# A change to a kernel

A Trainium2 kernel in raw Bass. Each change is traced through the code before it is run; then its result is given, and at the end why.

## The inputs

From the reference program:

~~~python
kernel_name = 'mk_adaln_ffn_d2_seqx_r4_870a35'
~~~

The reference program's inputs, by name, type and shape:

~~~text
x: float32 [4, 512, 512]
fside_BxSxS_0: float32 [4, 512, 512]
cond_512: float32 [4, 128]
L0_cond_w: float32 [512]
L0_cond_u: float32 [512]
L0_ffn_gate_w: float32 [16, 512]
L0_ffn_w1: float32 [16, 352, 512]
L0_ffn_w2: float32 [16, 512, 352]
L0_ffn_w3: float32 [16, 352, 512]
L0_ffn_sw1: float32 [704, 512]
L0_ffn_sw2: float32 [512, 704]
L0_ffn_sw3: float32 [704, 512]
L1_cond_w: float32 [512]
L1_cond_u: float32 [512]
L1_ffn_w1: float32 [2048, 512]
L1_ffn_b1: float32 [2048]
L1_ffn_ln_g: float32 [2048]
L1_ffn_ln_b: float32 [2048]
L1_ffn_w2: float32 [512, 2048]
L1_ffn_b2: float32 [512]
~~~

## The kernel

This version passes the check below. Parts that the changes do not touch are left out, as marked.

~~~python
from contextlib import ExitStack
import concourse.bass as bass
from concourse import mybir
P = 128
F32 = mybir.dt.float32
F32R = mybir.dt.float32r
BF16 = mybir.dt.bfloat16
I32 = mybir.dt.int32
ALU = mybir.AluOpType
ACT = mybir.ActivationFunctionType
AX_X = mybir.AxisListType.X
B, T, C = 4, 512, 512
CK = C // P
TT = T // P
NT = B * TT
E, TOPK = 16, 2
F = 352
FT = 3
SF = 704
SFT = 6
INNER = 2048
IK = INNER // P
NBLK = (B * T * TOPK + E * (P - 1)) // P
# ... lines 24 to 26 left out
ROUND = 12582912.0
EPS = 1e-5
def ds(i, n=1):
    return bass.ds(i, n)
def f32(ap):
    return ap.bitcast(F32)
def build(nc, xT, kT, x, cond, wu, gate, sw13, sw2, w13, w2, w1p, w2p, b1, lng, lnb, b2, out,
          xslots, yslots, yshared, upto=5):
    with ExitStack() as ctx:
        base = nc.sbuf_base
        base += -base % 64
# ... lines 38 to 44 stand in the diff
        def size(shape, dt):
            n = 2 if dt == BF16 else 4
            for s in shape[1:]:
                n *= s
            return n
        def place(offset, tensors):
            got = []
            for name, shape, dt in tensors:
                got.append(at(name, shape, dt, offset))
                offset += size(shape, dt) + (-size(shape, dt) % 64)
            return got, offset
        def keep(name, shape, dt):
            return at(name, shape, dt, region(size(shape, dt)))
        ident = keep("ident", [P, P], F32)
        ident_b = keep("ident_b", [P, P], BF16)
# ... lines 60 to 72 stand in the diff
        A = region(2 * 4 * (2 * CK * SF + SFT * C))
        Bx = region(2 * 2 * CK * T * 4)
        Ch = region(2 * SFT * T * 4)
        D = region(NT * C * 4)
        W = region(40960)
        Y = region(2 * C * 4)
        assert top[0] <= nc.sbuf_usable_end, (top[0], nc.sbuf_usable_end)
        ratio = at("ratio", [P, B * CK, T], F32, Bx)
        (w1q, w2q), _ = place(W, [("w1q", [P, NPIECE, PIECE], BF16), ("w2q", [P, NPIECE, PIECE], BF16)])
# ... lines 82 to 92 left out
        def wait(eng, sem, value):
            if type(value) is not int or value > 0:
                eng.wait_ge(sem, value)
        class Sems:
            def __init__(self, ctx_, tag):
                self.ctx, self.tag, self.made = ctx_, tag, {}
            def __getitem__(self, name):
                if name not in self.made:
                    self.made[name] = self.ctx.enter_context(nc.semaphore(f"{self.tag}_{name}"))
# ... lines 102 to 109 stand in the diff
            def _(sp):
                sp.dma_start(cond_sb[:], cond).then_inc(s["small_in"], 16)
                sp.dma_start(wu_sb[:], wu).then_inc(s["small_in"], 16)
            @block.gpsimd
            def _(pool):
                pool.memset(ones[:], 1.0).then_inc(s["tables"], 1)
                pool.memset(ident[:], 0.0).then_inc(s["tables"], 1)
                pool.wait_ge(s["tables"], 2)
                pool.affine_select(out=ident[:], in_=ident[:], compare_op=ALU.not_equal, fill=1.0, base=0,
                                   pattern=[[-1, P]], channel_multiplier=1).then_inc(s["tables"], 1)
                pool.wait_ge(s["tables"], 3)
                pool.tensor_copy(ident_b[:], ident[:]).then_inc(s["tables"], 1)
            @block.tensor
            def _(pe):
                pe.wait_ge(s["small_in"], 32)
                pe.wait_ge(s["tables"], 1)
                pe.matmul(ps_c[:, 0:B], ones[:], cond_sb[:], start=True, stop=True).then_inc(s["cond_sum"], 1)
            @block.scalar
            def _(act):
                act.wait_ge(s["small_in"], 32)
                wv = wu_sb[:].rearrange("p (l k) c -> p l k c", k=2)[:, :, 0, :]
                act.activation(ea[:], wv, ACT.Exp).then_inc(s["exp_w"], 1)
                act.wait_ge(s["exp_w"], 1)
                act.activation(ea[:], ea[:], ACT.Exp, scale=-1.0).then_inc(s["exp_w"], 1)
                act.wait_ge(s["cond_sum"], 1)
                act.activation(tf[:], ps_c[:, 0:B], ACT.Exp, scale=-1.0).then_inc(s["exp_s"], 1)
            @block.vector
            def _(dve):
                dve.wait_ge(s["exp_s"], 1)
                dve.tensor_scalar(tf[:], tf[:], 1.0, None, ALU.add).then_inc(s["tf"], 1)
                dve.wait_ge(s["tf"], 1)
                dve.reciprocal(tf[:], tf[:]).then_inc(s["tf"], 1)
                dve.wait_ge(s["tf"], 2)
                dve.tensor_scalar(dfac[:], tf[:], 0.5, 0.5, ALU.mult, ALU.add).then_inc(s["tf"], 1)
                dve.tensor_scalar(ofac[:], tf[:], 0.2, 0.8, ALU.mult, ALU.add).then_inc(s["tf"], 1)
# ... lines 145 to 151 left out
        def wkv(layer, s, bufs):
            k_in, x_in, ev, uv, fw, bw, mixed = bufs
# ... lines 154 to 183 left out
            def prep_pool(pool, b, c):
                p, u = c % 2, CK * b + c
                pool.wait_ge(s["ek_ready"], u + 1)
                pool.tensor_tensor(ev[:, p, 0], ev[:, p, 1], k_in[:, p], ALU.mult).then_inc(s["ev_ready"], 1)
                pool.wait_ge(s["eu_ready"], u + 1)
                pool.tensor_tensor(uv[:, p, 0], uv[:, p, 1], k_in[:, p], ALU.mult).then_inc(s["uv_ready"], 1)
            def mix_dve(dve, b, c, first):
# ... lines 191 to 207 left out
                dve.tensor_tensor(fw[:], fw[:], uv[:, p], ALU.add).then_inc(s["step"], 1)
                dve.wait_ge(s["step"], steps * u + 6)
                if with_x:
                    dve.wait_ge(s["ex"], 2 * u + 2)
                    dve.scalar_tensor_tensor(out=fw[:, 1], in0=fw[:, 1], scalar=1e-8, in1=x_in[:, p],
                                             op0=ALU.max, op1=ALU.mult).then_inc(s["step"], 1)
                else:
                    dve.tensor_scalar(fw[:, 1], fw[:, 1], 1e-8, None, ALU.max).then_inc(s["step"], 1)
                dve.wait_ge(s["step"], steps * u + 7)
                dve.reciprocal(fw[:, 1], fw[:, 1]).then_inc(s["step"], 1)
                dve.wait_ge(s["step"], steps * u + 8)
                if not first:
# ... lines 220 to 226 stand in the diff
            return
        tok = at("tok", [P, NT, C], F32, D)
        with ExitStack() as st:
            s = Sems(st, "m")
            bufs = wkv_buffers("0", W)
            load, prep_dve, prep_act, prep_pool, mix_dve = wkv(0, s, bufs)
            mixed = bufs[-1]
            (s13h, s13l, s2h, s2l), _ = place(A, [
# ... lines 235 to 244 left out
            ps_t = st.enter_context(nc.psum_tensor("ps_t", [P, TT, P], F32))
            ps_l = st.enter_context(nc.psum_tensor("ps_l", [P, 512], F32))
            ps_u = st.enter_context(nc.psum_tensor("ps_u", [P, 2, 2, T], F32))
            ps_y = st.enter_context(nc.psum_tensor("ps_y", [P, 2, C], F32))
# ... lines 249 to 251 left out
            for f in range(SFT):
                rows = min(P, SF - f * P)
# ... lines 254 to 287 left out
            def _(pool):
# ... lines 289 to 300 left out
                for c in range(CK):
                    if c + 1 < CK:
                        prep_pool(pool, 0, c + 1)
                    for n in range(cut[c], cut[c + 1]):
                        _, hi, lo, rows, cols = pieces[n]
# ... lines 306 to 320 left out
            def _(act):
# ... lines 322 to 345 left out
                for c in range(CK):
                    if c + 1 < CK:
                        prep_act(act, 0, c + 1)
                    for n in range(cut[c], cut[c + 1]):
                        _, hi, _, rows, cols = pieces[n]
# ... lines 351 to 410 left out
            def _(pe):
                def turn(b, c, first_unit, first_batch):
# ... lines 413 to 417 left out
                    for t in range(TT):
                        last = pe.transpose(ps_t[:, t], m[:, t * P:(t + 1) * P], ident[:])
# ... lines 420 to 422 left out
                    for t in range(TT):
                        last = pe.matmul(ps_lg[:, t], m[:, t * P:(t + 1) * P], gate_sb[:, c], start=(c == 0 and t == 0),
# ... lines 425 to 427 left out
                def up(b, f, first):
                    n = SFT * b + f
                    r = rows_of(f)
                    if f % 2 == 0 and not first:
                        pe.wait_ge(s["hidden"], n)
                    if f == 0:
                        pe.wait_ge(s["x_lo"], CK * (b + 1))
                    for w in range(2):
                        for c in range(CK):
                            hi, lo = s13h[:, w, c, f * P:f * P + r], s13l[:, w, c, f * P:f * P + r]
                            rh = xh[:, ds(b % 2), c].rearrange("p a t -> p (a t)")
                            rl = xl[:, ds(b % 2), c].rearrange("p a t -> p (a t)")
                            for i, (l_, r_) in enumerate(((hi, rh), (hi, rl), (lo, rh))):
                                last = pe.matmul(ps_u[0:r, f % 2, w], l_, r_, start=(c == 0 and i == 0),
                                                 stop=(c == CK - 1 and i == 2))
                    last.then_inc(s["up_done"], 1)
                def down(b, t, first):
                    y = TT * b + t
                    if not first:
                        pe.wait_ge(s["y_evicted"], y - 1)
                    if t == 0:
                        pe.wait_ge(s["h_lo"], SFT * (b + 1))
                    for f in range(SFT):
                        r = rows_of(f)
                        hi, lo = hh[0:r, f, t * P:(t + 1) * P], hl[0:r, f, t * P:(t + 1) * P]
                        for i, (l_, r_) in enumerate(((hi, s2h[0:r, f]), (hi, s2l[0:r, f]), (lo, s2h[0:r, f]))):
                            last = pe.matmul(ps_y[:, t % 2], l_, r_, start=(f == 0 and i == 0),
                                             stop=(f == SFT - 1 and i == 2))
                    last.then_inc(s["down_done"], 1)
# ... lines 457 to 478 left out
        with ExitStack() as st:
            s = Sems(st, "r")
            NW = 2 * NPIECE
            (raw,), _ = place(A, [("raw", [P, NW, PIECE], F32)])
            tables, end = place(Ch, [
                ("below", [P, P], BF16), ("ones_b", [P, P], BF16), ("mask", [P, NT, E], BF16),
                ("index16", [P, E], F32), ("full", [P, NT], F32), ("block_no", [1, NBLK + 1], F32),
                ("top", [P, NT], F32), ("cand", [P, NT, E], F32), ("chosen", [P, TOPK, NT, E], F32),
# ... lines 487 to 498 stand in the diff
            block = st.enter_context(nc.Block())
            @block.sync
            def _(sp):
# ... lines 502 to 504 left out
            def _(pool):
                pool.memset(ones_b[:], 1.0).then_inc(s["tables"], 1)
                pool.wait_ge(s["tables"], 1)
                pool.affine_select(out=below[:], in_=ones_b[:], compare_op=ALU.is_gt, fill=0.0, base=0,
                                   pattern=[[1, P]], channel_multiplier=-1).then_inc(s["tables"], 1)
                pool.iota(index16[:], pattern=[[1, E]], base=-E, channel_multiplier=0,
                          allow_small_or_imprecise_dtypes=True).then_inc(s["tables"], 1)
                pool.iota(full[:], pattern=[[P, NT]], base=0, channel_multiplier=0,
                          allow_small_or_imprecise_dtypes=True).then_inc(s["tables"], 1)
                pool.iota(block_no[:], pattern=[[1, NBLK + 1]], base=0, channel_multiplier=0,
                          allow_small_or_imprecise_dtypes=True).then_inc(s["tables"], 1)
# ... lines 516 to 523 left out
            def _(act):
                act.wait_ge(s["centred"], 1)
                act.activation(probs[:], probs[:], ACT.Exp).then_inc(s["exped"], 1)
                for m in range(NW):
# ... lines 528 to 530 left out
                    act.activation(junk2[:], raw[:, m], ACT.Abs,
                                   accum_out=abs_sum[:, m:m + 1]).then_inc(s["abs_summed"], 1)
# ... lines 533 to 537 left out
            def _(pe):
# ... lines 539 to 541 left out
                for t in range(NT - 1):
                    last = pe.matmul(ps_r[:, t + 1:NT], ones_b[:], mask[:, t].unsqueeze(1).to_broadcast([P, NT - 1 - t, E]),
                                     start=False, stop=t == NT - 2, skip_group_check=True)
                for t in range(NT):
                    last = pe.matmul(ps_n[:, 0:E], ones_b[:], mask[:, t], start=t == 0, stop=t == NT - 1)
# ... lines 547 to 550 left out
            def _(dve):
                done = [0]
                def step(ins):
                    ins.then_inc(s["route"], 1)
                    done[0] += 1
                    dve.wait_ge(s["route"], done[0])
# ... lines 557 to 561 left out
                dve.tensor_tensor(probs[:], probs[:], over_experts(top_[:]), ALU.subtract).then_inc(s["centred"], 1)
# ... lines 563 to 566 left out
                dve.wait_ge(s["tables"], 5)
# ... lines 568 to 584 left out
                step(dve.tensor_scalar(first_[:], first_[:], float(P), None, ALU.mult))
                step(dve.tensor_tensor(rank[:], ps_r[:], over_tiles(first_[:]), ALU.add))
                for k in range(TOPK):
                    step(dve.tensor_tensor(cand[:], chosen[:, k], rank[:], ALU.mult))
                    step(dve.tensor_reduce(slotf[:, k], cand[:], AX_X, ALU.add))
                dve.tensor_copy(slot[:], slotf[:]).then_inc(s["slots"], 1)
                step(dve.tensor_tensor(past[:], ends[0:1].unsqueeze(1).to_broadcast([1, NBLK + 1, E]),
                                       block_no[:].unsqueeze(2).to_broadcast([1, NBLK + 1, E]), ALU.is_le))
# ... lines 593 to 603 stand in the diff
                step(dve.reciprocal(winv[:], wscale[:]))
                for m in range(NW):
                    l = m // NPIECE
                    dve.tensor_scalar(raw[:, m], raw[:, m], winv[:, l:l + 1], -1.0, ALU.mult, ALU.max).then_inc(s["scaled"], 1)
                    if m:
                        dve.wait_ge(s["scaled"], m)
                        dve.tensor_scalar(raw[:, m - 1], raw[:, m - 1], 1.0, ROUND, ALU.min, ALU.add).then_inc(s["rounded"], 1)
                dve.wait_ge(s["scaled"], NW)
                dve.tensor_scalar(raw[:, NW - 1], raw[:, NW - 1], 1.0, ROUND, ALU.min, ALU.add).then_inc(s["rounded"], 1)
        if upto < 3:
            return
# ... lines 615 to 620 stand in the diff
                ("wdh", [P, 2, FT, C], F32R), ("wdl", [P, 2, FT, C], F32R)])
            assert end <= Bx
            (rawu, rawd, rows_in, hid, gatev, ah, al, bh, bl, ev, uv, fw, bw), end = place(Ch, [
                ("rawu", [P, CK, 2 * F], F32), ("rawd", [P, FT, C], F32), ("rows_in", [P, 2, C], F32),
                ("hid", [P, FT * P], F32), ("gatev", [P, F], F32),
                ("ah", [P, 2, CK, P], F32R), ("al", [P, 2, CK, P], F32R),
                ("bh", [P, FT, P], F32R), ("bl", [P, FT, P], F32R),
                ("ev1", [P, 2, T], F32),
# ... lines 629 to 635 stand in the diff
            ps_1 = st.enter_context(nc.psum_tensor("ps_1", [P, 512], F32))
            ps_3 = st.enter_context(nc.psum_tensor("ps_3", [P, 512], F32))
            ps_o = st.enter_context(nc.psum_tensor("ps_o", [P, 2, C], F32))
            block = st.enter_context(nc.Block())
            decay1 = decay[:, 1].rearrange("p b c -> p (b c)")
            out1 = unit_out[:].rearrange("p b c -> p (b c)")
# ... lines 642 to 645 left out
            def rows(j):
                return min(P, F - j * P)
            def every_block(eng, body):
# ... lines 649 to 651 left out
                with eng.Fori(1, NBLK // R) as j:
                    for i in range(R):
                        body(R * j + i, i % 2, 2 * j + i // PER, i % PER)
                for i in range(R * (NBLK // R), NBLK):
                    body(i, i % 2, i // PER, i % PER)
            def is_first(i):
# ... lines 658 to 704 stand in the diff
                    if not first:
                        act.wait_ge(s["x_turned"], i - 1)
                    act.dma_start(rows_in[:, p], xslots[ds(i * P, P)]).then_inc(s[f"rows_in{p}"], 16)
                def k_load(u, p, first):
                    if not first:
                        act.wait_ge(s["uv_ready"], u - 1)
                    act.dma_start(k_in[:, p], k_units[ds(u)].rearrange("a p t -> p (a t)")).then_inc(s[f"k_in{p}"], 16)
# ... lines 712 to 716 left out
                def a_hi(i, p, two_before):
                    act.wait_ge(s["x_turned"], i + 1)
                    if two_before:
                        act.wait_ge(s["up_done"], i)
                    act.activation(ah[:, p], ps_x[:], ACT.Copy).then_inc(s["a_hi"], 1)
                def b_hi(i):
                    act.wait_ge(s["h_turned"], i + 1)
                    if not is_first(i):
                        act.wait_ge(s["down_done"], i + 1)
                    act.activation(bh[:], ps_h[:, 0:FT], ACT.Copy).then_inc(s["b_hi"], 1)
                def evict(i, p):
                    act.wait_ge(s["down_done"], i + 2)
                    if type(i) is not int or i >= 2:
                        act.wait_ge(s[f"y_out{p}"], 8 * (i - p))
# ... lines 731 to 749 stand in the diff
                    return (p - part) % 2
# ... lines 751 to 763 stand in the diff
                b_hi(NBLK - 1)
                evict(NBLK - 1, (NBLK - 1) % 2)
                act.wait_ge(s["y_out0"], 16 * ((NBLK + 1) // 2))
                act.wait_ge(s["y_out1"], 16 * (NBLK // 2))
            @block.vector
            def _(dve):
                def a_lo(i, p):
                    dve.wait_ge(s["a_hi"], i + 1)
                    dve.tensor_tensor(al[:, p], ps_x[:], f32(ah[:, p]), ALU.subtract).then_inc(s["a_lo"], 1)
                def b_lo(i):
                    dve.wait_ge(s["b_hi"], i + 1)
                    dve.tensor_tensor(bl[:], ps_h[:, 0:FT], f32(bh[:]), ALU.subtract).then_inc(s["b_lo"], 1)
                def hidden(i):
                    dve.wait_ge(s["silu"], i + 1)
# ... lines 778 to 783 stand in the diff
                    dve.tensor_scalar(ev[:, 1], k_in[:, p], 30.0, None, ALU.min).then_inc(s["clipped"], 1)
                    dve.tensor_scalar(uv[:, 1], k_in[:, p], u1[:, ds(u)], 30.0, ALU.add, ALU.min).then_inc(s["clipped"], 1)
                def scan(u, to, j, back):
                    d = decay1[:, ds(u)].to_broadcast([P, T])
                    o, i_ = (to[:, j, ::-1], ev[:, j, ::-1]) if back else (to[:, j], ev[:, j])
                    dve.tensor_tensor_scan(o, d, i_, 0.0, ALU.mult, ALU.add).then_inc(s["step"], 1)
                def early(u, p, part):
                    if part == 0:
                        dve.wait_ge(s["exped"], 2 * u + 1)
                        dve.tensor_tensor(ev[:, 0], ev[:, 1], k_in[:, p], ALU.mult).then_inc(s["ev_ready"], 1)
# ... lines 794 to 796 left out
                    if part == 1:
                        scan(u, bw, 0, True)
                        dve.wait_ge(s["step"], STEPS * u + 4)
                        dve.scalar_tensor_tensor(out=fw[:, :, 0:T - 1], in0=bw[:, :, 1:T], scalar=decay1[:, ds(u)],
                                                 in1=fw[:, :, 0:T - 1], op0=ALU.mult, op1=ALU.add).then_inc(s["step"], 1)
                    if part == 2:
                        dve.wait_ge(s["step"], STEPS * u + 7)
                        dve.reciprocal(fw[:, 1], fw[:, 1]).then_inc(s["step"], 1)
                def late(u, p, part):
                    if part == 0:
                        scan(u, bw, 1, True)
                    if part == 1:
                        dve.wait_ge(s["exped"], 2 * u + 2)
                        dve.tensor_tensor(uv[:, 0], uv[:, 1], k_in[:, p], ALU.mult).then_inc(s["uv_ready"], 1)
                        dve.wait_ge(s["uv_ready"], u + 1)
                        dve.wait_ge(s["step"], STEPS * u + 5)
                        dve.tensor_tensor(fw[:], fw[:], uv[:], ALU.add).then_inc(s["step"], 1)
                        dve.wait_ge(s["step"], STEPS * u + 6)
                        dve.tensor_scalar(fw[:, 1], fw[:, 1], 1e-8, None, ALU.max).then_inc(s["step"], 1)
                    if part == 2:
                        dve.wait_ge(s["step"], STEPS * u + 8)
                        dve.scalar_tensor_tensor(out=ratio[:, ds(u)].rearrange("p a t -> p (a t)"), in0=fw[:, 0],
                                                 scalar=out1[:, ds(u)], in1=fw[:, 1],
                                                 op0=ALU.mult, op1=ALU.mult).then_inc(s["ratio"], 1)
                        if type(u) is not int or u < NUNIT - 1:
# ... lines 822 to 831 stand in the diff
                    hidden(i)
# ... lines 833 to 845 stand in the diff
                b_lo(NBLK - 1)
                early(NUNIT - 1, (NUNIT - 1) % 2, PER - 1)
                late(NUNIT - 1, (NUNIT - 1) % 2, PER - 1)
            @block.tensor
            def _(pe):
                def turn_x(i, p):
# ... lines 852 to 854 left out
                    for c in range(CK):
                        last = pe.transpose(ps_x[:, c], rows_in[:, p, c * P:(c + 1) * P], ident[:])
                    last.then_inc(s["x_turned"], 1)
                def turn_h(i):
                    pe.wait_ge(s["hidden"], i + 1)
                    if not is_first(i):
                        pe.wait_ge(s["b_lo"], i)
# ... lines 862 to 907 stand in the diff
        assert end <= Bx
        (alpha, quant1, ssq, amax1, half, minus1, consts), _ = place(Y, [
            ("alpha", [P, NT], F32), ("quant1", [P, NT], F32), ("ssq", [P, NT], F32),
            ("amax1", [P, NT], F32), ("half", [P, NT], F32), ("minus1", [P, NT], F32),
            ("consts", [P, 6], F32)])
        with ExitStack() as st:
# ... lines 914 to 919 left out
            ps_r = st.enter_context(nc.psum_tensor("ps_r4", [P, 2, CK, P], F32))
# ... lines 921 to 941 left out
            def _(pe):
                for t in range(NT):
                    wait(pe, s["mixed"], t - 1)
                    for c in range(CK):
                        last = pe.transpose(ps_r[:, t % 2, c], ratio[:, CK * (t // TT) + c, (t % TT) * P:(t % TT + 1) * P], ident[:])
# ... lines 947 to 966 left out
                    dve.tensor_tensor(z1[:, t], sig[:, t % 2], ps_r[:, t % 2].rearrange("p c n -> p (c n)"), ALU.mult).then_inc(s["mixed"], 1)
# ... lines 968 to 996 left out
        with ExitStack() as st:
            s = Sems(st, "f")
            big, end = place(Bx, [
# ... lines 1000 to 1009 left out
            ps_q = st.enter_context(nc.psum_tensor("ps_q", [P, CK, P], BF16))
            ps_i = st.enter_context(nc.psum_tensor("ps_i", [P, INNER], F32))
            ps_k = st.enter_context(nc.psum_tensor("ps_k", [P, 2, IK // 2, P], BF16))
            ps_z = st.enter_context(nc.psum_tensor("ps_z", [P, C], F32))
# ... lines 1014 to 1028 left out
                def step(t, p):
                    if there(t - 1):
                        sp.wait_ge(s["out_ready"], 2 * (t - 1) + 2)
                        sp.dma_start(out[ds(t - 1)].rearrange("a p n -> p (a n)"), out_sb[:, 1 - p]).then_inc(s[f"out{1 - p}"], 16)
# ... lines 1033 to 1045 left out
                def step(t, p):
                    def col(v):
                        return v[:, p:p + 1]
                    steps = 5
                    pool.wait_ge(s["gelu"], t + 1)
                    tiny(col(negmu), col(gsum), const(0), ALU.mult, "negmu")
                    pool.wait_ge(s["var"], t + 1)
                    tiny(col(vsum), col(vsum), const(1), ALU.mult, "tiny")
                    pool.wait_ge(s["tiny"], steps * t + 1)
                    tiny(col(vsum), col(vsum), const(2), ALU.add, "tiny")
                    pool.wait_ge(s["tiny"], steps * t + 2)
                    tiny(col(rstd), col(vsum), half[:, 0:1], ALU.pow, "rstd")
                    pool.wait_ge(s["hsq"], t + 1)
                    tiny(col(hsum), col(hsum), const(1), ALU.mult, "tiny")
                    pool.wait_ge(s["tiny"], steps * t + 3)
                    tiny(col(hsum), col(hsum), const(2), ALU.add, "tiny")
                    pool.wait_ge(s["tiny"], steps * t + 4)
                    tiny(col(r2), col(hsum), half[:, 0:1], ALU.pow, "r2")
                    pool.wait_ge(s["peak"], t + 1)
                    tiny(col(inv2), col(m2), minus1[:, 0:1], ALU.pow, "tiny")
                    tiny(col(beta), col(m2), const(3), ALU.mult, "beta")
                    pool.wait_ge(s["tiny"], steps * t + 5)
                    tiny(col(inv2), col(inv2), const(4), ALU.mult, "inv2")
                    pool.wait_ge(s["inv2"], t + 1)
                    tiny(col(quant2), col(r2), col(inv2), ALU.mult, "quant2")
# ... lines 1071 to 1082 left out
                def step(t, p):
                    if there(t + 1):
                        wait(act, s["xq"], t + 1)
                        act.activation(moved1[:], z1[:, ds(t + 1)].rearrange("p a n -> p (a n)"), ACT.Copy, bias=ROUND,
                                       scale=quant1[:, ds(t + 1)]).then_inc(s["moved1"], 1)
                    if there(t):
                        act.wait_ge(s["pre"], t + 1)
                        act.activation(hid5[:, p], pre[:, p], ACT.Tanh, scale=0.5).then_inc(s["tanh"], 1)
                        act.wait_ge(s["silu2"], t + 1)
                        act.activation(hid5[:, p], pre[:, p], ACT.Gelu, scale=0.5, accum_out=gsum[:, p:p + 1]).then_inc(s["gelu"], 1)
                    if there(t - 1):
                        act.wait_ge(s["normed"], t)
                        act.wait_ge(s["var"], t)
                        act.activation(junk[:], hid5[:, 1 - p], ACT.Square, accum_out=hsum[:, 1 - p:2 - p]).then_inc(s["hsq"], 1)
                        act.wait_ge(s["quant2"], t)
                        wait(act, s["hq"], t - 1)
                        act.activation(moved[:], hid5[:, 1 - p], ACT.Copy, bias=ROUND, scale=quant2[:, 1 - p:2 - p]).then_inc(s["moved"], 1)
                    if there(t):
                        act.wait_ge(s["negmu"], t + 1)
                        wait(act, s["hsq"], t)
                        act.activation(junk[:], hid5[:, p], ACT.Square, bias=negmu[:, p:p + 1], accum_out=vsum[:, p:p + 1]).then_inc(s["var"], 1)
                    if there(t - 1):
                        act.wait_ge(s["h_turned"], t)
                        wait(act, s["down_done"], t - 1)
                        act.activation(hqT[:], ps_k[:].rearrange("p a k n -> p (a k) n"), ACT.Copy).then_inc(s["hqT"], 1)
# ... lines 1108 to 1160 left out
            def _(pe):
                def step(t, p):
                    if there(t + 1):
                        pe.wait_ge(s["xq"], t + 2)
                        wait(pe, s["xqT"], t + 1)
                        for c in range(CK):
                            last = pe.transpose(ps_q[:, c], xq[:, c * P:(c + 1) * P], ident_b[:])
                        last.then_inc(s["x_turned"], 1)
                        pe.wait_ge(s["xqT"], t + 2)
                        wait(pe, s["pre"], t + 1)
                        for n in range(INNER // C):
                            for c in range(CK):
                                last = pe.matmul(ps_i[:, n * C:(n + 1) * C], xqT[:, 1 - p, c],
                                                 w1q[:, 2 * c + n // 2, (n % 2) * C:(n % 2 + 1) * C], start=c == 0, stop=c == CK - 1)
                        last.then_inc(s["up_done"], 1)
                    if there(t - 1):
                        pe.wait_ge(s["hq"], t)
                        wait(pe, s["hqT"], t - 1)
                        for k in range(IK):
                            last = pe.transpose(ps_k[:, k // 8, k % 8], hq[:, k * P:(k + 1) * P], ident_b[:])
                        last.then_inc(s["h_turned"], 1)
                        pe.wait_ge(s["hqT"], t)
                        wait(pe, s["out_ready"], 2 * (t - 2) + 1)
                        for k in range(IK):
                            last = pe.matmul(ps_z[:], hqT[:, k], w2q[:, k // 2, (k % 2) * C:(k % 2 + 1) * C],
                                             start=k == 0, stop=k == IK - 1)
                        last.then_inc(s["down_done"], 1)
# ... lines 1188 to 1230 left out
~~~

## The check

Each version is built for the chip and then run in the instruction-level simulator with its race detector on. The run must end, and the outputs must be finite and agree with the reference within bounds. A version can fail by a data race, a semaphore race, a deadlock, NaN or inf, wrong values, a read of memory that it has not written, or a refusal by the build. The simulator fills memory that was never written with NaN and refuses most reads of bytes that still belong to an earlier tile.

## Change 1, to the kernel above

~~~diff
--- before.py
+++ after.py
@@ -38,7 +38,7 @@
         top = [base]
         def region(nbytes):
             at = top[0]
-            top[0] += nbytes + (-nbytes % 64)
+            top[0] += nbytes + (-nbytes % 32)
             return at
         def at(name, shape, dt, offset):
             return nc.alloc_sbuf_tensor_at(name, shape, dt, offset=offset)
@@ -60,13 +60,13 @@
         ones = keep("ones", [P, P], F32)
         decay = keep("decay", [P, 2, B, CK], F32)
         wu_sb = keep("wu_sb", [P, 4, CK], F32)
-        ofac = keep("ofac", [P, B], F32)
         probs = keep("probs", [P, NT, E], F32)
         weight = keep("weight", [P, TOPK, NT], F32)
         slot = keep("slot", [P, TOPK, NT], I32)
         block_expert = keep("block_expert", [1, NBLK + 1], I32)
-        block_buffer = keep("block_buffer", [1, NBLK + 1], I32)
-        last_use = keep("last_use", [1, E], I32)
+        fresh = keep("fresh", [1, NBLK + 1], I32)
+        turn_before = keep("turn_before", [1, NBLK + 1], I32)
+        turn = keep("turn", [1, NBLK + 1], I32)
         unit_out = keep("unit_out", [P, B, CK], F32)
         unit_u = keep("unit_u", [P, B, CK], F32)
         wscale = keep("wscale", [P, 2], F32)
@@ -102,8 +102,9 @@
                 return self.made[name]
         with ExitStack() as st:
             s = Sems(st, "c")
-            (cond_sb, ea, tf, dfac), _ = place(A, [
-                ("cond_sb", [P, B], F32), ("ea", [P, 2, CK], F32), ("tf", [P, B], F32), ("dfac", [P, B], F32)])
+            (cond_sb, ea, tf, dfac, ofac), _ = place(A, [
+                ("cond_sb", [P, B], F32), ("ea", [P, 2, CK], F32), ("tf", [P, B], F32), ("dfac", [P, B], F32),
+                ("ofac", [P, B], F32)])
             ps_c = st.enter_context(nc.psum_tensor("ps_c", [P, 512], F32))
             block = st.enter_context(nc.Block())
             @block.sync
@@ -220,7 +221,7 @@
                     dve.wait_ge(s["mixed_read" if with_x else "turned"], u - 1)
                     if with_x:
                         dve.wait_ge(s["x_lo"], u - 1)
-                dve.scalar_tensor_tensor(out=mixed[:, p], in0=fw[:, 0], scalar=ofac[:, ds(b)], in1=fw[:, 1],
+                dve.scalar_tensor_tensor(out=mixed[:, p], in0=fw[:, 0], scalar=unit_out[:, ds(b), c], in1=fw[:, 1],
                                          op0=ALU.mult, op1=ALU.mult).then_inc(s["mixed_ready"], 1)
             return load, prep_dve, prep_act, prep_pool, mix_dve
         if upto < 1:
@@ -487,12 +488,12 @@
                 ("rank", [P, NT, E], F32), ("many", [P, E, NT], F32), ("blocks", [P, E], F32),
                 ("ends", [P, E], F32), ("first", [P, E], F32), ("slotf", [P, TOPK, NT], F32),
                 ("count", [P, E], F32), ("past", [1, NBLK + 1, E], F32), ("owner", [1, NBLK + 1], F32),
-                ("before", [1, NBLK + 1], F32),
+                ("change", [1, NBLK + 1], F32), ("changes", [1, NBLK + 1], F32),
                 ("abs_sum", [P, NW], F32), ("wtotal", [P, 2], F32), ("winv", [P, 2], F32),
                 ("junk2", [P, PIECE], BF16)])
             assert end <= D
             (below, ones_b, mask, index16, full, block_no, top_, cand, chosen, rank, many, blocks,
-             ends, first_, slotf, count, past, owner, before, abs_sum, wtotal, winv, junk2) = tables
+             ends, first_, slotf, count, past, owner, change, changes, abs_sum, wtotal, winv, junk2) = tables
             ps_r = st.enter_context(nc.psum_tensor("ps_r", [P, NT, E], F32))
             ps_n = st.enter_context(nc.psum_tensor("ps_n", [P, 512], F32))
             ps_w = st.enter_context(nc.psum_tensor("ps_w", [P, 512], F32))
@@ -593,11 +594,13 @@
                 step(dve.tensor_reduce(owner[:], past[:], AX_X, ALU.add))
                 step(dve.tensor_scalar(owner[:], owner[:], float(E - 1), None, ALU.min))
                 step(dve.tensor_copy(block_expert[:], owner[:]))
-                step(dve.tensor_scalar(before[:], owner[:], 0.5, -0.25, ALU.mult, ALU.add))
-                step(dve.tensor_scalar(before[:], before[:], ROUND, None, ALU.add))
-                step(dve.tensor_scalar(before[:], before[:], ROUND, -2.0, ALU.subtract, ALU.mult))
-                step(dve.tensor_tensor(block_buffer[:], before[:], owner[:], ALU.add))
-                step(dve.tensor_scalar(last_use[:], ends[0:1], 1.0, None, ALU.add))
+                dve.memset(change[:, 0:1], 0.0).then_inc(s["change0"], 1)
+                step(dve.tensor_tensor(change[:, 1:], owner[:, 1:], owner[:, 0:NBLK], ALU.is_gt))
+                dve.wait_ge(s["change0"], 1)
+                step(dve.tensor_tensor_scan(changes[:], ones[0:1, 0:NBLK + 1], change[:], 0.0, ALU.mult, ALU.add))
+                step(dve.tensor_copy(fresh[:], change[:]))
+                step(dve.tensor_copy(turn[:], changes[:]))
+                step(dve.tensor_scalar(turn_before[:], changes[:], -1.0, 0.0, ALU.add, ALU.max))
                 dve.wait_ge(s["abs_total"], 1)
                 step(dve.tensor_reduce(wtotal[:], ps_w[:, 0:NW].rearrange("p (l n) -> p l n", l=2), AX_X, ALU.add))
                 step(dve.tensor_scalar(wscale[:], wtotal[:], 1.0 / (C * INNER), 1e-5, ALU.mult, ALU.max))
@@ -615,6 +618,8 @@
         with ExitStack() as st:
             s = Sems(st, "e")
             NU, ND = CK, FT
+            NV = 3
+            NG = NU - NV + ND
             PER = 3
             (wuh, wul, wdh, wdl), end = place(A, [
                 ("wuh", [P, 2, CK, 2 * F], F32R), ("wul", [P, 2, CK, 2 * F], F32R),
@@ -629,7 +634,7 @@
                 ("uv1", [P, 2, T], F32),
                 ("fw1", [P, 2, T], F32), ("bw1", [P, 2, T], F32)])
             assert end <= W, (end, W)
-            (k_in, zeros), end = place(W + 32768, [("k_in1", [P, 2, T], F32), ("zeros", [P, 1], F32)])
+            (k_in,), end = place(W + 32768, [("k_in1", [P, 2, T], F32)])
             assert end <= Y
             ps_x = st.enter_context(nc.psum_tensor("ps_x", [P, CK, P], F32))
             ps_h = st.enter_context(nc.psum_tensor("ps_h", [P, 4, P], F32))
@@ -658,47 +663,42 @@
                 return type(i) is int and i == 0
             def is_last(i):
                 return type(i) is int and i == NBLK - 1
+            def lo_count(n, j):
+                return (s["vec_lo"], NV * n + j + 1) if j < NV else (s["pool_lo"], NG * n + j - NV + 1)
+            def buffer(t, n, j):
+                return t[:, ds(n % 2), j].rearrange("p a n -> p (a n)")
+            def when_fresh(eng, i, turns, load_):
+                changed = eng.value_load(fresh[0:1, ds(i)], min_val=0, max_val=1)
+                with eng.If(changed > 0):
+                    load_(i, eng.value_load(turns[0:1, ds(i)], min_val=0, max_val=E - 1))
             @block.sync
             def _(sp):
-                def weights(e, first):
+                def weights(i, before):
+                    e = sp.value_load(block_expert[0:1, ds(i)], min_val=0, max_val=E - 1)
                     for j in range(NU):
-                        if not first:
-                            sp.wait_ge(s["wu_lo"], NU * (e - 1) + j + 1)
+                        if not is_first(i):
+                            sp.wait_ge(*lo_count(before, j))
                         sp.dma_start(rawu[:, j], w13[ds(e), j].rearrange("a p n -> p (a n)")).then_inc(s[f"wu_in{j}"], 16)
                     for j in range(ND):
-                        if not first:
-                            sp.wait_ge(s["wd_lo"], ND * (e - 1) + j + 1)
+                        if not is_first(i):
+                            sp.wait_ge(s["pool_lo"], NG * before + NU - NV + j + 1)
                         sp.dma_start(rawd[0:rows(j), j], w2[ds(e), j * P:j * P + rows(j)].rearrange("a p n -> p (a n)")).then_inc(s[f"wd_in{j}"], 16)
-                weights(0, True)
-                with sp.Fori(1, E) as e:
-                    weights(e, False)
+                weights(0, 0)
+                with sp.Fori(1, NBLK) as i:
+                    when_fresh(sp, i, turn_before, weights)
             @block.gpsimd
             def _(pool):
-                def expert(e, p, two_before):
-                    for j in range(NU):
-                        if j == 0 and two_before:
-                            used = pool.value_load(last_use[0:1, ds(e - 2)], min_val=1, max_val=NBLK + 1)
-                            pool.wait_ge(s["up_done"], used)
-                        pool.wait_ge(s[f"wu_in{j}"], 16 * (e + 1))
-                        pool.tensor_tensor(wuh[:, p, j], rawu[:, j], zeros[:].to_broadcast([P, 2 * F]), ALU.add).then_inc(s["wu_hi"], 1)
-                        pool.wait_ge(s["wu_hi"], NU * e + j + 1)
-                        pool.tensor_tensor(wul[:, p, j], rawu[:, j], f32(wuh[:, p, j]), ALU.subtract).then_inc(s["wu_lo"], 1)
+                def split(i, n):
+                    for j in range(NV, NU):
+                        pool.wait_ge(s["wu_hi"], NU * n + j + 1)
+                        pool.tensor_tensor(buffer(wul, n, j), rawu[:, j], f32(buffer(wuh, n, j)), ALU.subtract).then_inc(s["pool_lo"], 1)
                     for j in range(ND):
                         r = rows(j)
-                        if j == 0 and two_before:
-                            used = pool.value_load(last_use[0:1, ds(e - 2)], min_val=1, max_val=NBLK + 1)
-                            pool.wait_ge(s["down_done"], used)
-                        pool.wait_ge(s[f"wd_in{j}"], 16 * (e + 1))
-                        pool.tensor_tensor(wdh[0:r, p, j], rawd[0:r, j], zeros[0:r].to_broadcast([r, C]), ALU.add).then_inc(s["wd_hi"], 1)
-                        pool.wait_ge(s["wd_hi"], ND * e + j + 1)
-                        pool.tensor_tensor(wdl[0:r, p, j], rawd[0:r, j], f32(wdh[0:r, p, j]), ALU.subtract).then_inc(s["wd_lo"], 1)
-                pool.memset(zeros[:], 0.0).then_inc(s["zeros"], 1)
-                pool.wait_ge(s["zeros"], 1)
-                pool.wait_ge(s["wd_lo"], ND)
-                expert(1, 1, False)
-                with pool.Fori(1, E // 2) as j:
-                    expert(2 * j, 0, True)
-                    expert(2 * j + 1, 1, True)
+                        pool.wait_ge(s["wd_hi"], ND * n + j + 1)
+                        pool.tensor_tensor(buffer(wdl, n, j)[0:r], rawd[0:r, j], f32(buffer(wdh, n, j)[0:r]), ALU.subtract).then_inc(s["pool_lo"], 1)
+                split(0, 0)
+                with pool.Fori(1, NBLK) as i:
+                    when_fresh(pool, i, turn, split)
             @block.scalar
             def _(act):
                 def rows_load(i, p, first):
@@ -731,19 +731,40 @@
                     act.activation(y_sb[:, p], ps_o[:, p], ACT.Copy).then_inc(s["y_evicted"], 1)
                     act.wait_ge(s["y_evicted"], i + 1)
                     act.dma_start(yslots[ds(i * P, P)], y_sb[:, p]).then_inc(s[f"y_out{p}"], 16)
+                def split_up(i, n):
+                    for j in range(NU):
+                        act.wait_ge(s[f"wu_in{j}"], 16 * (n + 1))
+                        if j == 0 and not is_first(i):
+                            act.wait_ge(s["up_done"], i)
+                        act.activation(buffer(wuh, n, j), rawu[:, j], ACT.Copy).then_inc(s["wu_hi"], 1)
+                def split_down(i, n):
+                    for j in range(ND):
+                        r = rows(j)
+                        act.wait_ge(s[f"wd_in{j}"], 16 * (n + 1))
+                        if j == 0 and not is_first(i):
+                            act.wait_ge(s["down_done"], i)
+                        act.activation(buffer(wdh, n, j)[0:r], rawd[0:r, j], ACT.Copy).then_inc(s["wd_hi"], 1)
                 def body(i, p, u, part):
+                    if not (type(i) is int and i >= NBLK - 2):
+                        rows_load(i + 2, p, False)
+                    if not is_last(i):
+                        changed = act.value_load(fresh[0:1, ds(i + 1)], min_val=0, max_val=1)
+                        n = act.value_load(turn[0:1, ds(i + 1)], min_val=0, max_val=E - 1)
                     if not is_first(i):
                         b_hi(i - 1)
                     if not is_last(i):
                         a_hi(i + 1, 1 - p, not is_first(i))
+                        with act.If(changed > 0):
+                            split_up(i + 1, n)
                     if part == 0 and type(u) is not int or type(u) is int and part == 0 and 1 <= u < NUNIT - 1:
                         k_load(u + 1, (part_parity(p, part) + 1) % 2, False)
                     act.wait_ge(s["up_done"], i + 2)
                     act.activation(gatev[:], ps_1[:, 0:F], ACT.Silu).then_inc(s["silu"], 1)
                     if not is_first(i):
                         evict(i - 1, 1 - p)
-                    if not (type(i) is int and i >= NBLK - 2):
-                        rows_load(i + 2, p, False)
+                    if not is_last(i):
+                        with act.If(changed > 0):
+                            split_down(i + 1, n)
                     if part == PER - 1:
                         exps(u + 1)
                 def part_parity(p, part):
@@ -751,13 +772,8 @@
                 for p in range(2):
                     rows_load(p, p, True)
                     k_load(p, p, True)
-                for j in range(NU):
-                    act.wait_ge(s[f"wu_in{j}"], 16)
-                    act.activation(wuh[:, 0, j], rawu[:, j], ACT.Copy).then_inc(s["wu_hi"], 1)
-                for j in range(ND):
-                    r = rows(j)
-                    act.wait_ge(s[f"wd_in{j}"], 16)
-                    act.activation(wdh[0:r, 0, j], rawd[0:r, j], ACT.Copy).then_inc(s["wd_hi"], 1)
+                split_up(0, 0)
+                split_down(0, 0)
                 a_hi(0, 0, False)
                 exps(0)
                 every_block(act, body)
@@ -778,6 +794,10 @@
                     if not is_first(i):
                         dve.wait_ge(s["h_turned"], i)
                     dve.tensor_tensor(hid[:, 0:F], gatev[:], ps_3[:, 0:F], ALU.mult).then_inc(s["hidden"], 1)
+                def w_lo(i, n):
+                    for j in range(NV):
+                        dve.wait_ge(s["wu_hi"], NU * n + j + 1)
+                        dve.tensor_tensor(buffer(wul, n, j), rawu[:, j], f32(buffer(wuh, n, j)), ALU.subtract).then_inc(s["vec_lo"], 1)
                 STEPS = 8
                 def clip(u, p):
                     dve.wait_ge(s[f"k_in{p}"], 8 * (u - p) + 16)
@@ -822,10 +842,15 @@
                             clip(u + 1, 1 - p)
                 def body(i, p, u, part):
                     pu = (p - part) % 2
+                    if not is_last(i):
+                        changed = dve.value_load(fresh[0:1, ds(i + 1)], min_val=0, max_val=1)
+                        n = dve.value_load(turn[0:1, ds(i + 1)], min_val=0, max_val=E - 1)
                     if not is_first(i):
                         b_lo(i - 1)
                     if not is_last(i):
                         a_lo(i + 1, 1 - p)
+                        with dve.If(changed > 0):
+                            w_lo(i + 1, n)
                     if part == 0 and not is_first(u):
                         dve.wait_ge(s["ratio"], u)
                     early(u, pu, part)
@@ -833,13 +858,7 @@
                     late(u, pu, part)
                 dve.memset(hid[:, F:FT * P], 0.0).then_inc(s["up_done"], 1)
                 dve.memset(hid[:, 0:F], 0.0).then_inc(s["down_done"], 1)
-                for j in range(NU):
-                    dve.wait_ge(s["wu_hi"], j + 1)
-                    dve.tensor_tensor(wul[:, 0, j], rawu[:, j], f32(wuh[:, 0, j]), ALU.subtract).then_inc(s["wu_lo"], 1)
-                for j in range(ND):
-                    r = rows(j)
-                    dve.wait_ge(s["wd_hi"], j + 1)
-                    dve.tensor_tensor(wdl[0:r, 0, j], rawd[0:r, j], f32(wdh[0:r, 0, j]), ALU.subtract).then_inc(s["wd_lo"], 1)
+                w_lo(0, 0)
                 a_lo(0, 0)
                 clip(0, 0)
                 every_block(dve, body)
@@ -862,46 +881,46 @@
                     for f in range(FT):
                         last = pe.transpose(ps_h[:, f], hid[:, f * P:(f + 1) * P], ident[:])
                     last.then_inc(s["h_turned"], 1)
-                def owner_of(i):
-                    return (pe.value_load(block_expert[0:1, ds(i)], min_val=0, max_val=E - 1),
-                            pe.value_load(block_buffer[0:1, ds(i)], min_val=0, max_val=1))
-                def up(i, p):
-                    e, q = owner_of(i)
+                def up(i, p, n):
                     pe.wait_ge(s["a_lo"], i + 1)
                     for c in range(CK):
-                        pe.wait_ge(s["wu_lo"], NU * e + c + 1)
+                        pe.wait_ge(*lo_count(n, c))
                         for w, ps in enumerate((ps_1, ps_3)):
-                            hi, lo = (v[:, ds(q), c, w * F:(w + 1) * F].rearrange("p a n -> p (a n)") for v in (wuh, wul))
-                            for n, (l_, r_) in enumerate(((ah, hi), (ah, lo), (al, hi))):
-                                last = pe.matmul(ps[:, 0:F], l_[:, p, c], r_, start=(c == 0 and n == 0),
-                                                 stop=(c == CK - 1 and n == 2))
+                            hi, lo = (buffer(v, n, c)[:, w * F:(w + 1) * F] for v in (wuh, wul))
+                            for k, (l_, r_) in enumerate(((ah, hi), (ah, lo), (al, hi))):
+                                last = pe.matmul(ps[:, 0:F], l_[:, p, c], r_, start=(c == 0 and k == 0),
+                                                 stop=(c == CK - 1 and k == 2))
                     last.then_inc(s["up_done"], 1)
-                def down(i, p):
-                    e, q = owner_of(i)
+                def down(i, p, n):
                     pe.wait_ge(s["b_lo"], i + 1)
-                    pe.wait_ge(s["wd_lo"], ND * e + ND)
+                    pe.wait_ge(s["pool_lo"], NG * n + NG)
                     if type(i) is not int or i >= 2:
                         pe.wait_ge(s["y_evicted"], i - 1)
                     for f in range(FT):
                         r = rows(f)
-                        hi, lo = (v[0:r, ds(q), f].rearrange("p a n -> p (a n)") for v in (wdh, wdl))
-                        for n, (l_, r_) in enumerate(((bh, hi), (bh, lo), (bl, hi))):
-                            last = pe.matmul(ps_o[:, p], l_[0:r, f], r_, start=(f == 0 and n == 0),
-                                             stop=(f == FT - 1 and n == 2))
+                        hi, lo = (buffer(v, n, f)[0:r] for v in (wdh, wdl))
+                        for k, (l_, r_) in enumerate(((bh, hi), (bh, lo), (bl, hi))):
+                            last = pe.matmul(ps_o[:, p], l_[0:r, f], r_, start=(f == 0 and k == 0),
+                                             stop=(f == FT - 1 and k == 2))
                     last.then_inc(s["down_done"], 1)
+                def turn_of(i):
+                    return pe.value_load(turn[0:1, ds(i)], min_val=0, max_val=E - 1)
                 def body(i, p, u, part):
+                    n = turn_of(i)
+                    if not is_first(i):
+                        n_before = turn_of(i - 1)
                     if not is_last(i):
                         turn_x(i + 1, 1 - p)
                     if not is_first(i):
                         turn_h(i - 1)
-                    up(i, p)
+                    up(i, p, n)
                     if not is_first(i):
-                        down(i - 1, 1 - p)
+                        down(i - 1, 1 - p, n_before)
                 pe.wait_ge(s["up_done"], 1)
                 turn_x(0, 0)
                 every_block(pe, body)
                 turn_h(NBLK - 1)
-                down(NBLK - 1, (NBLK - 1) % 2)
+                down(NBLK - 1, (NBLK - 1) % 2, turn_of(NBLK - 1))
         if upto < 4:
             return
         (x1, z1), end = place(A, [("x1", [P, NT, C], F32), ("z1", [P, NT, C], F32)])
~~~

### Trace

1. The hunks, in the diff's order.
 - `region` pads to 32 bytes instead of 64.
 - Kept tensors: `ofac`, `block_buffer` and `last_use` go; `fresh`, `turn_before` and `turn` (each [1, 48] I32) come.
 - `ofac` is placed in region A in the first phase.
 - `mix_dve` takes `unit_out[:, ds(b), c]` as its scalar.
 - Routing tables: `before` goes, `change` and `changes` come; new DVE steps fill the three kept tables.
 - Expert phase constants: `NV = 3`, `NG = 4`; `zeros` goes.
 - New helpers `lo_count`, `buffer`, `when_fresh`; SP and Pool loop over blocks and act only on fresh ones.
 - ACT makes every high part (`wu_hi`, `wd_hi`) and issues `rows_load` earlier. DVE makes low parts j = 0..2 (`vec_lo`); Pool makes j = 3 and the down parts (`pool_lo`).
 - PE picks the buffer by `n % 2` and waits on the new counts.

2. Space. NBLK = 6128 // 128 = 47. Large regions: A 69632, Bx 32768, Ch 24576, D 32768, W 40960, Y 4096, in all 204800. Kept tensors after: 512+256+512+128+64+1024+128+128+4*192+64+64+32 = 3680, against 3456 before. The total is 208480, against 208256, so growth is 224 bytes. The Trainium skill (SBUF page) gives about 208 KiB usable, 212992 bytes. What that leaves depends on `nc.sbuf_base` and on what the left-out lines place above `top[0]`, which are not printed. A fit is likely, not proved. Region A now starts at 32 mod 64; that page asks only for element alignment, so 4-byte data is legal. In Ch, two new 192-byte tables replace one, far below 24576.

3. Is `unit_out` the same factor as `ofac`? Both survive as [P, B...]; `out1` uses `unit_out` in the same position in the second layer. Its writer lies in omitted lines 145 to 151 or nearby, so equality is not visible. The operand `unit_out[:, ds(b), c]` is [P, 1], a legal pointer scalar. `ofac` in A sits after `dfac`, apart from the other three, and its printed writer is in that same phase. No printed later read of `ofac` remains.

4. Routing tables. `change[:, 1:]` has 47 elements, as do `owner[:, 1:]` and `owner[:, 0:NBLK]`. Element 0 comes from the memset, and `dve.wait_ge(s["change0"], 1)` stands before the scan that reads it. The scan computes 1.0 * state + change over 48 elements; `ones[0:1, 0:48]` was filled in the first phase. For owners 0,0,2,3 the result is change 0,0,1,1; turn 0,0,1,2; turn_before 0,0,0,1. Every dependent step goes through `step`, which waits on the previous one. A turn begins only where the owner rises, and `block_expert` still names that owner, so `max_val=E - 1` holds for turns. Values are small integers, exact in fp32.

5. Raw buffers. For turn n, SP waits with before = n - 1: `vec_lo` at 3(n-1)+j+1 for j < 3, and `pool_lo` at 4(n-1)+1 for j = 3. Pool's order per turn is j = 3, then three down parts, so counts are 4n+1, then 4n+2..4n+4. SP's rawd wait is `NG * before + NU - NV + j + 1` = 4(n-1)+j+2, which matches. Each low part reads the raw piece after `wu_hi` or `wd_hi`, so ACT's read of that piece has also ended. `rawu` and `rawd` reuse is ordered. DMA counts 16*(n+1) match one load per turn, and each `wu_in{j}` has one DMA in flight.

6. Split buffers, upper. In body(i) ACT calls `split_up(i + 1, n)`, waiting `up_done` >= i+1. `up_done` starts at 1 from the hid memset, so that value means up(i-1) ended. Turn n-2 owned blocks no later than i-1, because block i belongs to n-1. First trip: i = 0, wait >= 1, buffer 1 unused. Middle: i = 10, wait >= 11, up(9) done. Last: i = 45 splits for block 46; body(46) skips. DVE and Pool write `wul` only after this turn's `wu_hi`, so the same wait covers them.

7. Split buffers, lower. `split_down(i + 1, n)` waits `down_done` >= i+1; that counter also starts at 1, so down(i-1) has ended. Block i's down reads the other parity. PE's down waits `pool_lo` >= 4n+4, all three parts of that turn. Up waits 3n+c+1 for c < 3 and 4n+1 for c = 3. The final down uses `turn_of(NBLK - 1)`. Rows for piece 2 are 96 on write and read alike.

8. Can the waits form a cycle? Take fresh blocks in a row, turn n at block i+1.
 - DVE body(i) waits for ACT's split_up, which needs up(i-1) and the load of turn n.
 - up(i-1) needs `vec_lo` of its own turn, from DVE body(i-2), and hidden(i-2), from the same body.
 - SP must first finish rawd of turn n-1, needing Pool on n-2, whose `wd_hi` came from ACT body(i-2) at the latest. Then rawu of n needs the low parts of n-1, made in body(i-1); Pool reaches its j = 3 after n-2's down parts.
 - ACT's b_hi(i-1) needs PE's turn_h(i-1), which needs hidden(i-1) from DVE body(i-1). DVE finishes this before body(i).
 Every arrow points to an earlier body, so no cycle closes.
 - split_down(i+1) in ACT body(i) needs rawd of n, which waits Pool's n-1 down parts, whose `wd_hi` ACT issued in body(i-1).

9. The start. SP loads turn 0 without waits; ACT runs `split_up(0, 0)` and `split_down(0, 0)`, DVE `w_lo(0, 0)`, Pool `split(0, 0)`. The sums are wu_hi 4, wd_hi 3, vec_lo 3, pool_lo 4, exactly what turn 1 starts from. SP and Pool loops run 1..46; ACT and DVE look at i+1 = 1..46. The same set of fresh blocks is seen by all four.

10. The earlier `rows_load(i + 2, p, False)` waits `x_turned` >= i+1, meaning turn_x(i) has read slot p. PE does turn_x(i) in body(i-1), or before the loop for i = 0, so it does not wait for ACT's body(i). The slot is free and the previous load was consumed.

11. Operands. ACT Copy into F32R and Pool or DVE subtracts into F32R use forms the earlier version used. All inputs start at partition 0, so the quadrant hazard of the Trainium skill's VectorE page does not arise. Pool touches only SBUF. `buffer` gives [P, 704] or [P, 512]; its slice by `w * F` is 352 wide. `ds(n % 2)` with a loaded value has a printed kin in `xh[:, ds(b % 2), c]`. The `If` blocks hold engine-local instructions, and both ACT ones test the same value.

12. Weighing. No printed access is unordered and no count disagrees. The riskiest new access is the ACT overwrite of `wuh` in buffer n % 2 while PE may still use it; `act.wait_ge(s["up_done"], i)`, called with i + 1, closes it. What remains open is the SBUF limit, the unseen writer of `unit_out`, and the builder's handling of values around `If`. The forecast is a pass.

Verdict before the run: it passes the check (chance of passing: 80 in 100).

### Result

The version passed the check.

## Why change 1 passed

A near version was refused by the build:

~~~text
negative_wait: it waits on a semaphore against a negative constant, or a register that may be negative, for which a chip waits for ever: leave such a wait out: ['SP_tmp_2802', 'SP_tmp_2810', 'SP_tmp_2828', 'SP_tmp_2836', 'SP_tmp_2844']
loaded_wait: it waits on a semaphore against a value that is loaded from memory and that nothing bounds; a chip waits for ever on a negative one: load it with value_load(min_val=, max_val=), which asserts them, or wait against max(value, 0): ['SP_tmp_2802', 'SP_tmp_2810', 'SP_tmp_2828', 'SP_tmp_2836', 'SP_tmp_2844']
~~~

From that version to this one (the hunks that bear on the fault; 10 others are left out):

~~~diff
--- before.py
+++ after.py
@@ -67,4 +66,5 @@
         block_expert = keep("block_expert", [1, NBLK + 1], I32)
         fresh = keep("fresh", [1, NBLK + 1], I32)
+        turn_before = keep("turn_before", [1, NBLK + 1], I32)
         turn = keep("turn", [1, NBLK + 1], I32)
         unit_out = keep("unit_out", [P, B, CK], F32)
@@ -600,4 +601,5 @@
                 step(dve.tensor_copy(fresh[:], change[:]))
                 step(dve.tensor_copy(turn[:], changes[:]))
+                step(dve.tensor_scalar(turn_before[:], changes[:], -1.0, 0.0, ALU.add, ALU.max))
                 dve.wait_ge(s["abs_total"], 1)
                 step(dve.tensor_reduce(wtotal[:], ps_w[:, 0:NW].rearrange("p (l n) -> p l n", l=2), AX_X, ALU.add))
@@ -666,24 +668,23 @@
             def buffer(t, n, j):
                 return t[:, ds(n % 2), j].rearrange("p a n -> p (a n)")
-            def when_fresh(eng, i, load_):
+            def when_fresh(eng, i, turns, load_):
                 changed = eng.value_load(fresh[0:1, ds(i)], min_val=0, max_val=1)
-                n = eng.value_load(turn[0:1, ds(i)], min_val=0, max_val=E - 1)
                 with eng.If(changed > 0):
-                    load_(i, n)
+                    load_(i, eng.value_load(turns[0:1, ds(i)], min_val=0, max_val=E - 1))
             @block.sync
             def _(sp):
-                def weights(i, n):
+                def weights(i, before):
                     e = sp.value_load(block_expert[0:1, ds(i)], min_val=0, max_val=E - 1)
                     for j in range(NU):
                         if not is_first(i):
-                            sp.wait_ge(*lo_count(n - 1, j))
+                            sp.wait_ge(*lo_count(before, j))
                         sp.dma_start(rawu[:, j], w13[ds(e), j].rearrange("a p n -> p (a n)")).then_inc(s[f"wu_in{j}"], 16)
                     for j in range(ND):
                         if not is_first(i):
-                            sp.wait_ge(s["pool_lo"], NG * (n - 1) + NU - NV + j + 1)
+                            sp.wait_ge(s["pool_lo"], NG * before + NU - NV + j + 1)
                         sp.dma_start(rawd[0:rows(j), j], w2[ds(e), j * P:j * P + rows(j)].rearrange("a p n -> p (a n)")).then_inc(s[f"wd_in{j}"], 16)
                 weights(0, 0)
                 with sp.Fori(1, NBLK) as i:
-                    when_fresh(sp, i, weights)
+                    when_fresh(sp, i, turn_before, weights)
             @block.gpsimd
             def _(pool):
@@ -698,5 +699,5 @@
                 split(0, 0)
                 with pool.Fori(1, NBLK) as i:
-                    when_fresh(pool, i, split)
+                    when_fresh(pool, i, turn, split)
             @block.scalar
             def _(act):
~~~

The place most open to a break is SP's wait before it reloads `rawu` and `rawd` for a new turn. The count must name the previous turn, and the builder must be able to prove it non-negative.

The near version loaded `turn` with `min_val=0` and waited on `lo_count(n - 1, j)` and `NG * (n - 1) + NU - NV + j + 1`. At the bound n = 0 the seven values are -2, -1, 0, -3 for `rawu` and -2, -1, 0 for `rawd`. Five are negative, and the message lists five SP registers; pairing them with these waits is likely, as the message does not name the lines. A fresh block has turn 1 or more, so the `If` would have kept those values out at run time; the bounds do not record that.

This version computes the previous turn on DVE with `turn_before[:], changes[:], -1.0, 0.0, ALU.add, ALU.max`, and SP loads it through `turns` with `min_val=0`. The seven lower bounds become 1, 2, 3, 1 and 2, 3, 4. For every fresh block `turn_before` equals turn - 1, so the ordering of the raw buffers is unchanged.

The deciding rule, no register wait that may be negative, comes from the message. On the buffer side, `act.wait_ge(s["up_done"], i)`, called with i + 1, keeps `wuh` from being overwritten early.

On a chip. No chip run of this version is shown, and a pass in the simulator leaves that open.

The trace in hindsight. The forecast was right. Steps 5 to 7 decided it: the reload and overwrite counts agree when recounted. Step 8 is false at "Every arrow points to an earlier body": DVE body(i) waits in `w_lo(i + 1, n)` for the `wu_hi` that ACT makes in body(i), the same trip. The `b_hi(i - 1)` that stands before that split also waits for `turn_h(i - 1)` in PE body(i), again the same trip. No cycle shows in the printed waits, since the split itself waits only for up(i-1) and a load that needs body(i-1), and `turn_h(i - 1)` waits only for `hidden` and `b_lo` counts that DVE reaches in body(i-1). The trace used before = n - 1 but never tested the lower bound of SP's wait values, the point on which the near version was refused. The space sum of 208480 holds, and the pass settles the fit. Step 3 left the writer of `unit_out` to omitted lines; the pass settles that its values serve.

To carry over. When a semaphore wait is computed from a loaded index minus one, put the declared minimum into the formula and check that no wait goes below zero, even where an `If` rules the case out at run time.
